# Projecting and splitting Q and K one block earlier: new order of the shared-PSUM stages, a two-slot `xt`, and a re-ordered SP queue for storing and placing the parts

A Trainium2 kernel in raw Bass, reviewed for correctness before it was run.

## The reference

~~~python
import numpy as np
import jax
import jax.numpy as jnp
def _softmax(x, axis=-1):
    return jax.nn.softmax(x, axis=axis)
def _gelu(x):
    return jax.nn.gelu(x, approximate=True)
def _silu(x):
    return jax.nn.silu(x)
def _sigmoid(x):
    return jax.nn.sigmoid(x)
def _layernorm(x, axis=-1, eps=1e-05):
    m = jnp.mean(x, axis=axis, keepdims=True)
    v = jnp.var(x, axis=axis, keepdims=True)
    return (x - m) / jnp.sqrt(v + eps)
def _scatter_add(tgt, idx, src, axis=0):
    return tgt.at[idx].add(src)
def _segment_sum(src, seg, n):
    return jax.ops.segment_sum(src, seg, n)
kernel_name = 'mk_seq_postln_d1_jaxref_r8_4d3ddc'
def setup_inputs(seed: int=0):
    np.random.seed(seed)
    _w = jnp.asarray
    def _L0_attn_setup():
        import jax, jax.numpy as jnp
        import numpy as np
        B, S, D_IN, D_OUT, H = (2, 256, 128, 128, 16)
        HD = D_OUT // H
        key = jax.random.key(seed)
        ks = jax.random.split(key, 6)
        x = jax.random.normal(ks[0], (B, S, D_IN), jnp.float32)
        Wq = jax.random.normal(ks[1], (D_IN, D_OUT), jnp.float32) * 0.02
        Wk = jax.random.normal(ks[2], (D_IN, D_OUT), jnp.float32) * 0.02
        Wv = jax.random.normal(ks[3], (D_IN, D_OUT), jnp.float32) * 0.02
        Wo = jax.random.normal(ks[4], (D_OUT, D_OUT), jnp.float32) * 0.02
        bo = jax.random.normal(ks[5], (D_OUT,), jnp.float32) * 0.02
        return {'x': x, 'Wq': Wq, 'Wk': Wk, 'Wv': Wv, 'Wo': Wo, 'bo': bo}
    _L0_attn_in = _L0_attn_setup()
    def _L0_ffn_setup():
        import jax, jax.numpy as jnp
        import numpy as np
        B, N, D, E, MULT = (4, 256, 128, 8, 4)
        F = D * MULT
        def _top2_gate(xn, Wg):
            logits = jnp.einsum('bnd,ed->bne', xn, Wg)
            probs = jax.nn.softmax(logits, axis=-1)
            top1 = jnp.argmax(probs, axis=-1)
            t1v = jnp.take_along_axis(probs, top1[..., None], axis=-1)[..., 0]
            masked = jnp.where(jax.nn.one_hot(top1, probs.shape[-1], dtype=bool), -jnp.inf, probs)
            top2 = jnp.argmax(masked, axis=-1)
            t2v = jnp.take_along_axis(masked, top2[..., None], axis=-1)[..., 0]
            denom = t1v + t2v + 1e-09
            combine = jnp.stack([t1v / denom, t2v / denom], axis=-1)
            idx = jnp.stack([top1, top2], axis=-1)
            return (combine, idx)
        key = jax.random.key(seed)
        ks = jax.random.split(key, 8)
        s_in = 1.0 / np.sqrt(D)
        s_hid = 1.0 / np.sqrt(F)
        return {'x': jax.random.normal(ks[0], (B, N, D), dtype=jnp.float32), 'gamma': jnp.ones((D,), dtype=jnp.float32), 'beta': jnp.zeros((D,), dtype=jnp.float32), 'Wg': jax.random.normal(ks[1], (E, D), dtype=jnp.float32) * s_in, 'W1': jax.random.normal(ks[2], (E, D, F), dtype=jnp.float32) * s_in, 'b1': jax.random.normal(ks[3], (E, F), dtype=jnp.float32) * 0.01, 'W2': jax.random.normal(ks[4], (E, F, D), dtype=jnp.float32) * s_hid, 'b2': jax.random.normal(ks[5], (E, D), dtype=jnp.float32) * 0.01}
    _L0_ffn_in = _L0_ffn_setup()
    _d = {'L0_attn_x': _L0_attn_in['x'], 'L0_attn_Wq': _L0_attn_in['Wq'], 'L0_attn_Wk': _L0_attn_in['Wk'], 'L0_attn_Wv': _L0_attn_in['Wv'], 'L0_attn_Wo': _L0_attn_in['Wo'], 'L0_attn_bo': _L0_attn_in['bo'], 'L0_ffn_gamma': _L0_ffn_in['gamma'], 'L0_ffn_beta': _L0_ffn_in['beta'], 'L0_ffn_Wg': _L0_ffn_in['Wg'], 'L0_ffn_W1': _L0_ffn_in['W1'], 'L0_ffn_b1': _L0_ffn_in['b1'], 'L0_ffn_W2': _L0_ffn_in['W2'], 'L0_ffn_b2': _L0_ffn_in['b2']}
    _x0 = _d['L0_attn_x']
    _d['L0_attn_x'] = jax.random.normal(jax.random.fold_in(jax.random.key(seed), 1), (16, 512, 128), dtype=_x0.dtype)
    del _x0
    return _d
def reference(L0_attn_x, L0_attn_Wq, L0_attn_Wk, L0_attn_Wv, L0_attn_Wo, L0_attn_bo, L0_ffn_gamma, L0_ffn_beta, L0_ffn_Wg, L0_ffn_W1, L0_ffn_b1, L0_ffn_W2, L0_ffn_b2):
    def _L0_attn_ref(x, Wq, Wk, Wv, Wo, bo):
        import jax, jax.numpy as jnp
        import numpy as np
        B, S, D_IN, D_OUT, H = (2, 256, 128, 128, 16)
        HD = D_OUT // H
        b, s, _ = x.shape
        def to_heads(t):
            return t.reshape(b, s, H, HD).transpose(0, 2, 1, 3)
        Q = to_heads(x @ Wq)
        K = to_heads(x @ Wk)
        V = to_heads(x @ Wv)
        scale = 1.0 / jnp.sqrt(jnp.asarray(HD, x.dtype))
        scores = jnp.einsum('bhqd,bhkd->bhqk', Q, K) * scale
        causal_mask = jnp.triu(jnp.ones((s, s), dtype=bool), k=1)
        scores = jnp.where(causal_mask, jnp.asarray(-1000000.0, scores.dtype), scores)
        weights = jax.nn.softmax(scores, axis=-1)
        attn = jnp.einsum('bhqk,bhkd->bhqd', weights, V)
        attn = attn.reshape(b, s, D_OUT)
        return attn @ Wo + bo
    def _L0_ffn_ref(x, gamma, beta, Wg, W1, b1, W2, b2):
        import jax, jax.numpy as jnp
        import numpy as np
        B, N, D, E, MULT = (4, 256, 128, 8, 4)
        F = D * MULT
        def _top2_gate(xn, Wg):
            logits = jnp.einsum('bnd,ed->bne', xn, Wg)
            probs = jax.nn.softmax(logits, axis=-1)
            top1 = jnp.argmax(probs, axis=-1)
            t1v = jnp.take_along_axis(probs, top1[..., None], axis=-1)[..., 0]
            masked = jnp.where(jax.nn.one_hot(top1, probs.shape[-1], dtype=bool), -jnp.inf, probs)
            top2 = jnp.argmax(masked, axis=-1)
            t2v = jnp.take_along_axis(masked, top2[..., None], axis=-1)[..., 0]
            denom = t1v + t2v + 1e-09
            combine = jnp.stack([t1v / denom, t2v / denom], axis=-1)
            idx = jnp.stack([top1, top2], axis=-1)
            return (combine, idx)
        residual = x
        mu = jnp.mean(x, axis=-1, keepdims=True)
        var = jnp.mean(jnp.square(x - mu), axis=-1, keepdims=True)
        xn = (x - mu) / jnp.sqrt(var + 1e-05) * gamma + beta
        combine, idx = _top2_gate(xn, Wg)
        n_expert = Wg.shape[0]
        onehot = jax.nn.one_hot(idx, n_expert, dtype=x.dtype)
        gates = jnp.einsum('bns,bnse->ebn', combine, onehot)
        def body(acc, params):
            w1, b1e, w2, b2e, g = params
            h = jax.nn.gelu(jnp.einsum('bnd,df->bnf', xn, w1) + b1e, approximate=True)
            y = jnp.einsum('bnf,fd->bnd', h, w2) + b2e
            return (acc + g[..., None] * y, None)
        out, _ = jax.lax.scan(body, jnp.zeros_like(x), (W1, b1, W2, b2, gates))
        return residual + out
    x = L0_attn_x
    x = _layernorm(x + _L0_attn_ref(x, L0_attn_Wq, L0_attn_Wk, L0_attn_Wv, L0_attn_Wo, L0_attn_bo), axis=-1)
    x = _layernorm(x + _L0_ffn_ref(x, L0_ffn_gamma, L0_ffn_beta, L0_ffn_Wg, L0_ffn_W1, L0_ffn_b1, L0_ffn_W2, L0_ffn_b2), axis=-1)
    return x
_drawn_inputs = setup_inputs
def setup_inputs(seed=0):
    import zlib
    import numpy as np
    out = dict(_drawn_inputs(seed))
    spreads = {'L0_ffn_gamma': (1.0, 0.2), 'L0_ffn_beta': (0.0, 0.1)}
    factors = {'L0_attn_Wq': 8.0,
     'L0_attn_Wk': 8.0,
     'L0_attn_Wv': 4.989,
     'L0_attn_Wo': 4.59,
     'L0_ffn_b1': 22.705,
     'L0_ffn_b2': 8.0}
    for name, (base, spread) in spreads.items():
        noise = np.random.default_rng([zlib.crc32(name.encode()), seed]).standard_normal(out[name].shape)
        drawn = base * np.exp(spread * noise) if base else spread * noise
        out[name] = jnp.asarray(drawn.astype(out[name].dtype))
    for name, factor in factors.items():
        out[name] = (out[name] * factor).astype(out[name].dtype)
    return out
~~~

## The kernel before

This version passed the check below.

Parts that the change does not touch are left out, as marked.

~~~python
from contextlib import ExitStack
import math
import concourse.bass as bass
from concourse import mybir
F32 = mybir.dt.float32
F32R = mybir.dt.float32r
BF16 = mybir.dt.bfloat16
I32 = mybir.dt.int32
ALU = mybir.AluOpType
ACT = mybir.ActivationFunctionType
AX = mybir.AxisListType
P = 128
HD = 8
EPS = 1e-5
NEG = -1.0e30
SKIP = 1 << 24
ROW = 132
class At:
    def __init__(self, value, parity, loop):
        self.value, self.parity, self.loop = value, parity % 2, loop
    def plus(self, k):
        return At(self.value + k, self.parity + k, self.loop)
# ... lines 23 to 34 left out
def build_program(nc, x, wq, wk, wv, wo, bo, gamma, beta, wg, w1, b1, w2, b2, out):
    NB, S, D = x.shape
    E, _, F = w1.shape
    NH = D // HD
    QB = S // P
    FC = F // P
    T = NB * S
    TOPK = 2
    FIRST = (0, NB - 4, NB)
    SEG = [(FIRST[k + 1] - FIRST[k]) * S for k in range(2)]
    REG = [n + P for n in SEG]
    BASE = [0, E * REG[0] + E * P]
    TILES = [n * TOPK // P + E for n in SEG]
    TILE0 = [0, TILES[0]]
    NT = sum(TILES)
    PAIRS = 3 * NH - 5
    SCALE = float(HD) ** -0.5
    GH = 4
    UNITS = 3 * NH // 2
    AUNITS = 3 * NH // 2
    ROUTE = 18
    RING = 12
    WEIGHTS = 6
# ... lines 58 to 60 left out
    rows_d = nc.dram_tensor("rows_d", (BASE[1] + E * REG[1] + E * P, ROW), F32, kind="Internal").ap()
    y_d = nc.dram_tensor("y_d", (T * TOPK, D), F32, kind="Internal").ap()
    qk_d = nc.dram_tensor("qk_d", (2, 2, NH // 2, 2 * HD, 8, S), BF16, kind="Internal").ap()
    w1_d = nc.dram_tensor("w1_d", (E, P, F), F32, kind="Internal").ap()
    w2_d = nc.dram_tensor("w2_d", (E, F, D), F32, kind="Internal").ap()
    att_d = nc.dram_tensor("att_d", (16, HD, NH, S // 16), F32, kind="Internal").ap()
    x2_d = nc.dram_tensor("x2_d", (NB, P, QB * D), F32, kind="Internal").ap()
    with ExitStack() as ctx:
        def sb(name, shape, dt=F32):
            return ctx.enter_context(nc.sbuf_tensor(name, shape, dt))
        def pb(name, shape):
            return ctx.enter_context(nc.psum_tensor(name, shape, F32))
        sems = {}
        def sem(name):
            if name not in sems:
                sems[name] = ctx.enter_context(nc.semaphore(name))
            return sems[name]
        kside = sb("kside", [P, 2, NH // 2, S], BF16)
        qarea = sb("qarea", [P, 18, S], BF16)
        qodd = sb("qodd", [P, NH // 2, S], BF16)
        qside = [qarea[:, 0:8], qodd]
        qparts, kparts = qarea[:, 8:11], qarea[:, 11:14]
        left = qarea[:, 14:18].rearrange("p r n -> p (r n)").bitcast(F32).rearrange("p (w n) -> p w n", w=2)
        probs = sb("probs", [P, 4, 6 * S])
        vpad = sb("vpad", [P, 2, QB, NH, 32])
        xin = sb("xin", [P, 2, QB, D])
        xbo = sb("xbo", [P, 2, QB, D])
        xt = sb("xt", [P, S])
        ucp = sb("ucp", [P, S])
        urec = sb("urec", [P, QB, 8])
        att = sb("att", [P, QB, D])
        attt = sb("attt", [P, S])
        rows16 = sb("rows16", [P, S])
        ysum = sb("ysum", [P, QB, D])
        x2 = sb("x2", [P, QB, D])
        xc = sb("xc", [P, QB, D])
        xn = sb("xn", [P, 2, QB, TOPK, ROW])
# ... lines 98 to 100 left out
        mt = sb("mt", [4 * GH, S], BF16)
        wq_s, wk_s, wv_s, wo_s = (sb(n, [P, D]) for n in ("wq_s", "wk_s", "wv_s", "wo_s"))
        wgt = sb("wgt", [P, E])
        bo_b, gam_b, bet_b = (sb(n, [P, D]) for n in ("bo_b", "gam_b", "bet_b"))
# ... lines 105 to 159 left out
        ps_v = pb("ps_v", [P, 512])
        ps_m = pb("ps_m", [P, 512])
        QSTART = [0, P, 2 * P, 3 * P]
        def of_unit(m, u):
            if u < 2:
                return probs[:, m % 4, 0:4 * S].rearrange("p (s n) -> p s n", s=2)[:, :, u * S:u * S + S - u * P]
            return probs[:, m % 4, 4 * S:6 * S].rearrange("p (s n) -> p s n", s=2)[:, :, 0:3 * P]
        def of_block(h, kb):
            c = (h % 2 * 2 + kb) * S if kb < 2 else (4 + h % 2) * S + (kb - 2) * 2 * P
            return probs[:, h // 2 % 4, c:c + S - kb * P]
        def diagonals(m, k):
            step = (S, 2 * P)[k]
            return probs[:, m % 4, 4 * S * k:4 * S * k + 4 * step].rearrange("p (a n) -> p a n", a=4)[:, :, 0:P]
        PER = {"xT": 1, "qT": 1, "kT": 1, "v": 1, "mT": 4, "uT": 2, "aT": 1, "wo": 1, "nT": 1}
        MISC = {1: ("mT", 0, 1), 2: ("qT", 1, 0), 4: ("v", 1, 0),
                5: ("mT", 0, 2), 6: ("uT", -1, 1), 8: ("aT", -1, 0), 9: ("mT", 0, 3), 10: ("nT", -2, 0),
                11: ("xT", 2, 0), 12: ("wo", -1, 0), 13: ("mT", 1, 0), 14: ("uT", 0, 0), 15: ("kT", 2, 0)}
        LG_STEP, RK_STEP = 12, 4
        def spare_of(b, back):
            if not b.loop and b.value + back >= NB:
                return ps_m[:, 0:(QB + 1) * E]
            return ring[:, 0, 0, 3 * P:3 * P + (QB + 1) * E]
        IN_TURN = [MISC[h] for h in sorted(MISC)]
        HALF = P // 2
        SPARE, MSTEP = 6, 16
        PARTS = ((slice(0, 3), slice(3, 5), slice(5, 6)), (slice(1, 6, 2), slice(0, 5, 4), slice(2, 3)))
        def ready(stage):
            return sem("ready_" + stage)
        def freed(stage):
            return sem("freed_" + stage)
        def iterations(eng, body, first=-1):
            for i in range(first, NB + 3):
                body(At(i, i, False))
        ONE_BANK = 2 * PAIRS + 2
# ... lines 194 to 203 left out
        STEPS = range(2 * PAIRS, LAST0 + LAST_STEP * NB + LAST_PARTS)
# ... lines 205 to 219 left out
        def load_heads(queue, t, w, done):
            for k in range(2):
                for p2 in range(2):
                    n = (8 * k + 4 * p2) * HD
                    of = w[:, 64 * k:64 * k + 64].rearrange("r (j p d) -> r p j d", j=GH, p=2)[:, p2]
                    queue.dma_start(t[:, n:n + GH * HD].rearrange("r (j d) -> r j d", j=GH), of).then_inc(
                        sem(done), 16)
        def fill_rows(sp, par):
            for what in range(2):
                sp.dma_start(qk_d[par, what].rearrange("m y k n -> (m y) k n")[:, SPARE:SPARE + 2],
                             fill[:, :] if what else across(fill[:, 1], 2)).then_inc(sem(f"filled{par}"), 16)
        def store_side(sp, b, what, part):
            name = "qk"[what]
            if part == 0:
                need(sp, sem(name + "_high"), 1, b, 1, sem("sp_passed"))
                need(sp, sem(name + "_placed0"), 16, b, -16, sem("sp_passed"))
                need(sp, sem(name + "_placed1"), 16, b, -16, sem("sp_passed"))
            else:
                need(sp, sem(name + "_parts"), 2, b, part, sem("sp_passed"))
            to = qk_d[b.parity, what].rearrange("m y k n -> (m y) k n")[:, PARTS[what][part]]
            of = (qparts, kparts)[what][:, part]
            sp.dma_start(to, of.unsqueeze(1).broadcast_to([P, 3 - part, S])).then_inc(sem(f"{name}_stored{part}"), 16)
        def place_side(sp, b, what):
            name = "qk"[what]
            if b.value < 2:
                sp.wait_ge(sem(f"filled{b.parity}"), 16 * 2)
            for part in range(3):
                need(sp, sem(f"{name}_stored{part}"), 16, b, 16, sem("sp_passed"))
            to = kside[:, b.parity] if what else qside[b.parity]
            of = qk_d[b.parity, what].rearrange("m y k n -> (y k) m n")
            for k in range(2):
                sp.dma_start(to[:, 4 * k:4 * k + 4], of[:, 4 * k:4 * k + 4]).then_inc(sem(f"{name}_placed{k}"), 16)
        def body_sp(sp, i):
            nxt, prev, ahead = i.plus(1), i.plus(-1), i.plus(2)
            if ahead.exists(NB):
                need(sp, sem("xbo_ready"), 1, i, 1, sem("sp_passed"))
                need(sp, ready("xT"), 1, i, 1, sem("sp_passed"))
                sp.dma_start(xin[:, ahead.parity], x_rows[bass.ds(ahead.value * S, S), :].rearrange(
                    "(i p) d -> p i d", p=P)).then_inc(sem(f"x_in{ahead.parity}"), 16)
            if nxt.exists(NB):
                first = not i.loop and i.value < 0
                for part in range(3):
                    store_side(sp, nxt, 1, part)
                need(sp, sem("scores_ready"), UNITS, i, 0, sem("sp_passed"))
                place_side(sp, nxt, 1)
                if not first:
                    for part in range(3):
                        store_side(sp, nxt, 0, part)
                    place_side(sp, nxt, 0)
            if i.loop or i.value < NB:
                store_attention(sp, prev)
                load_attention(sp, prev)
                store_x2(sp, prev.plus(-1))
        def store_x2(sp, b):
            if not b.exists(NB):
                return
            need(sp, sem("x2_ready"), 1, b, 1, sem("sp_passed"))
            sp.dma_start(x2_d[bass.ds(b.value, 1)].rearrange("a p n -> (a p) n"),
                         x2[:, :, :].rearrange("p q d -> p (q d)")).then_inc(sem("x2_stored"), 16)
        def store_attention(sp, b):
            if not b.exists(NB):
                return
            need(sp, freed("aT"), 1, b, 1, sem("sp_passed"))
            need(sp, sem("rows16_in"), 16, b, 0, sem("sp_passed"))
            sp.dma_start(att_d.rearrange("r d h o -> (d h) r o"),
                         attt[:, :].rearrange("p (r o) -> p r o", r=16)).then_inc(sem("att_stored"), 16)
        def load_attention(sp, b):
            if not b.exists(NB):
                return
            need(sp, sem("att_stored"), 16, b, 16, sem("sp_passed"))
            need(sp, ready("wo"), 1, b, 0, sem("sp_passed"))
            sp.dma_start(rows16[:, :], att_d.rearrange("r d h o -> (r d) (h o)")).then_inc(sem("rows16_in"), 16)
        block = ctx.enter_context(nc.Block())
        @block.sync
        def _(sp):
            sp.dma_start(xin[:, 0], x_rows[0:S, :].rearrange("(i p) d -> p i d", p=P)).then_inc(sem("x_in0"), 16)
            load_heads(sp, wk_s, wk, "wk_in")
            sp.wait_ge(sem("fill_set"), 2)
            fill_rows(sp, 0)
            load_heads(sp, wv_s, wv, "wv_in")
            sp.dma_start(wo_s[:], wo).then_inc(sem("weights_in"), 16)
            body_sp(sp, At(-1, 1, False))
            fill_rows(sp, 1)
            for t, w in ((bo_b, bo), (gam_b, gamma), (bet_b, beta)):
                sp.dma_start(t[:], w.unsqueeze(0).broadcast_to([P, D])).then_inc(sem("weights_in"), 16)
            sp.dma_start(wgt[:, :], wg.rearrange("e d -> d e"),
                         allow_slow_non_contiguous=True).then_inc(sem("weights_in"), 16)
            sp.dma_start(b1_r[:, :], b1.rearrange("e (c p) -> (e c) p", p=P)).then_inc(sem("weights_in"), 16)
            sp.wait_ge(sem("zrow_ready"), 1)
            for k in range(2):
                for e in range(E):
                    row = BASE[k] + E * REG[k] + e * P
                    sp.dma_start(rows_d[row:row + P, :], zrow[:, :]).then_inc(sem("pad_tiles"), 16)
            sp.dma_start(w1_d, w1).then_inc(sem("experts_out"), 16)
            sp.dma_start(w2_d, w2).then_inc(sem("experts_out"), 16)
            def load_experts(part):
                if part == 0:
                    sp.wait_ge(sem("experts_out"), 16 * 2)
                    for e in range(E):
                        sp.wait_ge(sem("scores_ready"), UNITS * (NB - 1) + e)
                        sp.dma_start(w1_s[:, e], w1_d[e]).then_inc(sem("experts_in"), 16)
                    sp.wait_ge(sem("xbo_ready"), NB)
                    sp.wait_ge(ready("xT"), NB)
                    sp.dma_start(b2_b, b2.unsqueeze(0).broadcast_to([P, E, D])).then_inc(sem("experts_in"), 16)
                else:
# ... lines 325 to 331 left out
            def pad_ends(k):
                sp.wait_ge(sem("ends_ready"), k + 1)
                for e in range(E):
                    row = sp.value_load(cnt_i[0:1, k, 2, e:e + 1], min_val=BASE[k],
                                        max_val=BASE[k] + E * REG[k] - P)
                    sp.dma_start(rows_d[bass.ds(row, P), :], zrow[:, :]).then_inc(sem("pad_tiles"), 16)
            def load_tile(m):
                if m >= NT:
# ... lines 340 to 347 left out
                row = sp.value_load(plan_i[0:1, 0, m:m + 1], min_val=0, max_val=BASE[1] + E * REG[1] + E * P - P)
                sp.dma_start(xs[:, m % RING, :], rows_d[bass.ds(row, P), :]).then_inc(sem(f"tile_in{m % RING}"), 16)
            AHEAD = 8
            def body(i):
# ... lines 352 to 404 left out
        def _(pool):
# ... lines 406 to 433 left out
            pool.affine_select(out=lowerb[:], in_=lowerb[:], pattern=[[-1, P]], compare_op=ALU.is_ge,
                               fill=1.0, base=0, channel_multiplier=1).then_inc(sem("consts"), 1)
            def low_parts(b, what):
                name = "qk"[what]
                parts = (qparts, kparts)[what]
                need(pool, freed(name + "T"), 1, b, 1)
                need(pool, sem(name + "_stored1"), 16, b, 0)
                pool.tensor_copy(parts[:, 1], left[:, what]).then_inc(sem(name + "_parts"), 1)
                need(pool, sem(name + "_parts"), 2, b, 1)
                need(pool, sem(name + "_stored2"), 16, b, 0)
                pool.tensor_tensor(parts[:, 2], left[:, what], parts[:, 1], ALU.subtract).then_inc(
                    sem(name + "_parts"), 1)
            for what in (1, 0):
# ... lines 447 to 469 left out
            def body(i):
                nxt, prev, rb, late = i.plus(1), i.plus(-1), i.plus(-2), i.plus(-3)
                for h in range(NH):
                    if i.exists(NB):
                        need(pool, sem("exp_done"), UNITS, i, 3 * (h // 2) + 2 + h % 2, sem("pool_passed"))
                        diag = diagonals(h // 2, h % 2)
                        pool.affine_select(out=diag, in_=diag, pattern=[[0, 4], [1, P]],
                                           compare_op=ALU.is_ge, fill=0.0, base=0,
                                           channel_multiplier=-1).then_inc(sem("masked"), 1)
                    if nxt.exists(NB) and nxt.value > 0 and h in (0, 3):
                        low_parts(nxt, int(h == 0))
                    if rb.exists(NB) and 7 <= h <= 9:
                        make_rows(pool, rb, h - 7)
                    if late.exists(NB) and 6 <= h <= 13:
                        q, k = (h - 6) // 2, (h - 6) % 2
                        if h == 6:
                            need(pool, sem("rows_sent"), 16 * TOPK * QB, late, 0, sem("pool_passed"))
                            need(pool, sem("slot_ready"), 1, late, 1, sem("pool_passed"))
                            need(pool, sem("xn_ready"), 1, late, 1, sem("pool_passed"))
                        pool.indirect_dma_start(
                            rows_d, bass.IndirectOffsetOnAxis(ap=slot[:, late.parity, k, q:q + 1], axis=0),
                            xn[:, late.parity, q, k, :], None).then_inc(sem("rows_sent"), 16)
                    if nxt.exists(NB) and h == 15:
                        need(pool, freed("wo"), 1, prev, 1, sem("pool_passed"))
                        need(pool, sem(f"x_in{nxt.parity}"), 8, nxt, 16 - 8 * nxt.parity, sem("pool_passed"))
                        if not i.loop and i.value < 0:
                            pool.wait_ge(sem("weights_in"), 16 * WEIGHTS)
                        pool.tensor_tensor(xbo[:, nxt.parity], xin[:, nxt.parity], across(bo_b[:], QB),
                                           ALU.add).then_inc(sem("xbo_ready"), 1)
                    if prev.exists(NB) and h == 14:
                        need(pool, sem("x2_ready"), 1, prev, 0, sem("pool_passed"))
# ... lines 501 to 504 left out
            def send(n):
# ... lines 506 to 508 left out
                pool.indirect_dma_start(
                    y_d, bass.IndirectOffsetOnAxis(ap=xs[:, n % RING, D:D + 1].bitcast(I32), axis=0),
                    ys[:, n % RING, :], None, bounds_check=T * TOPK - 1,
                    oob_is_err=False).then_inc(sem(f"sent{n % RING}"), 16)
            def rstd(pool, b):
                need(pool, sem("var"), 1, b, 1, sem("pool_passed"))
# ... lines 515 to 531 left out
            def make_rows(pool, b, part):
# ... lines 533 to 535 left out
                if part == 1:
                    need(pool, ready("nT"), 1, b.plus(-1), 0, sem("pool_passed"))
                    pool.tensor_copy(xn[:, b.parity, :, :, D].bitcast(I32), dest[:]).then_inc(sem("xn_steps"), 1)
                    need(pool, sem("xn_steps"), 4, b, 2, sem("pool_passed"))
                    pool.tensor_tensor(xn[:, b.parity, :, 0, 0:D], xc[:], across(bet_b[:], QB),
                                       ALU.add).then_inc(sem("xn_steps"), 1)
                    pool.tensor_scalar(dest[:], dest[:], float(TOPK * S), None, ALU.add).then_inc(sem("xn_steps"), 1)
                if part == 2:
                    need(pool, sem("xn_steps"), 4, b, 4, sem("pool_passed"))
                    pool.tensor_copy(xn[:, b.parity, :, 1, 0:D], xn[:, b.parity, :, 0, 0:D]).then_inc(
                        sem("xn_ready"), 1)
            iterations(pool, body)
# ... lines 548 to 571 left out
        def _(act):
            load_heads(act, wq_s, wq, "wq_in")
            def body(i):
                nxt, prev, rb = i.plus(1), i.plus(-1), i.plus(-2)
                for h in range(NH):
# ... lines 577 to 580 left out
                    for u in range(3):
# ... lines 582 to 592 left out
                        if u != 1 and h in (1, 5, 9, 11) and rb.exists(NB):
# ... lines 594 to 598 left out
                            second = h < 9
                            normalize(rb, int(second), 2 * (h in (5, 11)) + u // 2, xc if second else x2,
                                      "xc_ready" if second else "x2_ready")
                        if u == 2 and h == 8 and prev.exists(NB):
                            copy_attention(act, prev)
                        if u == 2 and h % 4 == 1:
                            copy_max(act, *((i, 1), (i, 2), (i, 3), (nxt, 0))[h // 4])
                        if u == 1:
                            middle(act, h, i, nxt, prev, rb)
                            if h % 4 == 2:
                                place_max(act, *((i, 1), (i, 2), (i, 3), (nxt, 0))[h // 4])
                        if u != 1:
                            for n in expert_steps(i, h)[u // 2:u // 2 + 1]:
                                hidden(n)
            def place_first_q(act, b):
                for part in range(3):
                    store_side(act, b, 0, part)
                place_side(act, b, 0)
            def copy_v(act, b):
                need(act, ready("v"), 1, b, 1)
                need(act, sem("pv_done"), 4, b.plus(-1), 0)
                if not b.loop and b.value == 0:
                    act.wait_ge(sem("vpad_set"), 1)
                of = ps_m[:].rearrange("p (a g j d) -> p a g j d", a=2 * QB, g=2, j=GH)
                to = vpad[:, b.parity].rearrange("p b (k g j) c -> p (b k) g j c", k=2, g=2)
                nc.scalar.activation(to[:, :, 0, :, 0:HD], of[:, :, 0], ACT.Copy)
                nc.scalar.activation(to[:, :, 1, :, 16:16 + HD], of[:, :, 1], ACT.Copy).then_inc(freed("v"), 1)
            def normalize(b, which, q, dst, done):
                ins = nc.scalar.activation(dst[:, q, :], ysum[:, q, :], ACT.Identity,
# ... lines 628 to 630 left out
            def copy_u(act, b, k):
                need(act, sem("pv_done"), 4, b, 2 * k + 2)
                need(act, ready("uT"), 2, b, k)
                nc.scalar.activation(ucp[:], ps_v[:], ACT.Copy).then_inc(sem("u_copied"), 1)
            def copy_max(act, b, g):
                if not b.exists(NB):
                    return
                need(act, ready("mT"), 4, b, g + 1)
                need(act, sem("max_placed"), 64, b, 16 * g)
                nc.scalar.activation(mt[:], ps_m[0:4 * GH, :], ACT.Copy).then_inc(freed("mT"), 1)
            def copy_x(act, b):
                need(act, ready("xT"), 1, b, 1)
                need(act, ready("v"), 1, b, 0)
                nc.scalar.activation(xt[:], ps_m[:], ACT.Copy).then_inc(freed("xT"), 1)
            def first_part(act, b, what):
                name = "qk"[what]
                need(act, ready(name + "T"), 1, b, 1)
                need(act, sem(name + "_stored0"), 16, b, 0)
                need(act, sem(name + "_parts"), 2, b, 0)
                nc.scalar.activation((qparts, kparts)[what][:, 0], ps_m[:], ACT.Copy).then_inc(sem(name + "_high"), 1)
            def middle(act, h, i, nxt, prev, rb):
                if h == 0 and nxt.value == 0:
                    copy_x(act, nxt)
                    first_part(act, nxt, 1)
                if h == 2 and nxt.exists(NB):
                    first_part(act, nxt, 0)
                    if nxt.value == 0:
                        place_first_q(act, nxt)
                if h == 11 and i.plus(2).exists(NB):
                    copy_x(act, i.plus(2))
                if h == 15 and i.plus(2).exists(NB):
                    first_part(act, i.plus(2), 1)
                if rb.exists(NB):
                    if h == 10:
                        need(act, ready("nT"), 1, rb, 1)
                        need(act, ready("lg"), 1, rb, 0)
                        nc.scalar.activation(xnt[:], ps_m[:], ACT.Copy).then_inc(freed("nT"), 1)
                    if h == 15:
                        need(act, sem("route"), ROUTE, rb, 2)
                        nc.scalar.activation(terms[:, :, 0:E], rt[:, 1], ACT.Exp, bias=tiny[:, :]).then_inc(
                            sem("gate_exp"), 1)
                if h == 1 and i.plus(-3).exists(NB):
                    need(act, sem("route"), ROUTE, i.plus(-3), 7)
                    nc.scalar.activation(terms[:, :, E], rv[:, 3], ACT.Exp).then_inc(sem("gate_exp"), 1)
            def copy_attention(act, prev):
                need(act, ready("aT"), 1, prev, 1)
                need(act, sem("att_stored"), 16, prev, 0)
                nc.scalar.activation(attt[:], ps_m[:], ACT.Copy).then_inc(freed("aT"), 1)
            def hidden(n):
                if n >= NT:
# ... lines 681 to 714 left out
        def _(pe):
            turn = {}
            def misc(i, name, off, place):
                b = i.plus(off)
                if not b.exists(NB):
                    return
                at = IN_TURN.index((name, off, place))
                for back in range(1, len(IN_TURN)):
                    n2, off2, place2 = IN_TURN[(at - back) % len(IN_TURN)]
                    b2_ = i.plus(off2 - (1 if at - back < 0 else 0))
                    if b2_.exists(NB):
                        need(pe, freed(n2), PER[n2], b2_, place2 + 1)
                        break
                if not i.loop and i.value >= NB and (name, i.value) in (("uT", NB), ("nT", NB + 1)):
                    pe.wait_ge(sem("route"), ROUTE * (i.value - 3) + 17)
                stages[name](b, place).then_inc(ready(name), 1)
            def tr(src):
                for q in range(QB):
                    ins = pe.transpose(ps_m[:, q * P:(q + 1) * P], src(q), ident[:])
                return ins
            def st_xT(b, place):
                need(pe, sem(f"x_in{b.parity}"), 8, b, 16 - 8 * b.parity)
                return tr(lambda q: xin[:, b.parity, q, :])
            def st_kT(b, place):
                need(pe, freed("xT"), 1, b, 1)
                if not b.loop and b.value == 0:
                    pe.wait_ge(sem("wk_in"), 16 * 4)
                return pe.matmul(ps_m[:], wk_s[:], xt[:], start=True, stop=True)
            def st_qT(b, place):
                if not b.loop and b.value == 0:
                    pe.wait_ge(sem("wq_in"), 16 * 4)
                return pe.matmul(ps_m[:], wq_s[:], xt[:], start=True, stop=True)
            def st_v(b, place):
                if not b.loop and b.value == 0:
                    pe.wait_ge(sem("wv_in"), 16 * 4)
                for q in range(QB):
                    ins = pe.matmul(ps_m[:, q * P:(q + 1) * P], xt[:, q * P:(q + 1) * P], wv_s[:],
                                    start=True, stop=True)
                return ins
            def st_mT(b, g):
                need(pe, sem("max_split"), 8, b, 2 * g + 2)
                for q in range(QB):
                    ins = pe.matmul(ps_m[0:4 * GH, q * P:(q + 1) * P],
                                    mhl[:, q].rearrange("p a b c -> p (a b c)"), identb[:], start=True, stop=True)
                return ins
            def st_uT(b, k):
                need(pe, sem("u_copied"), 2, b, k + 1)
                return tr(lambda q: ucp[:, q * P:(q + 1) * P])
            def st_aT(b, place):
                need(pe, freed("uT"), 2, b, 2)
                to = ps_m[:].rearrange("p (r o) -> p o r", r=16)
                for q in range(QB):
# ... lines 767 to 780 left out
            def spare(i, mb, h):
# ... lines 782 to 788 left out
                if not i.loop and i.value >= NB:
                    if h == LG_STEP and i.value == NB:
                        pe.wait_ge(freed("wo"), NB)
                    elif h == RK_STEP and i.value == NB:
                        pe.wait_ge(freed("uT"), 2 * NB - 1)
                    elif h == RK_STEP:
                        pe.wait_ge(freed("lg"), b.value + 1)
                if h == LG_STEP:
                    need(pe, freed("nT"), 1, b, 1)
                    need(pe, sem("route"), ROUTE, b.plus(-1), 17)
                    in_spare = spare_of(b, 2)
                    for q in range(QB):
                        ins = pe.matmul(in_spare[:, q * E:(q + 1) * E], xnt[:, q * P:(q + 1) * P],
                                        wgt[:], start=True, stop=True)
                    ins.then_inc(ready("lg"), 1)
                    return
                need(pe, sem("route"), ROUTE, b, 12)
# ... lines 806 to 808 left out
                for s in range(QB):
                    ins = pe.matmul(in_spare[:, (s + 1) * E:].rearrange("p (a e) -> p a e", e=E), onesb[:],
                                    across(onehot[:, s, :], QB - s), start=False, stop=(s == QB - 1))
                ins.then_inc(ready("rk"), 1)
            stages = dict(xT=st_xT, qT=st_qT, kT=st_kT, v=st_v, mT=st_mT, uT=st_uT, aT=st_aT, wo=st_wo,
                          nT=st_nT)
# ... lines 815 to 877 left out
            def values(b, g, kbs):
# ... lines 879 to 886 left out
                for kb in kbs:
                    for j in range(GH):
                        h = GH * g + j
                        ins = pe.matmul(ps_v[32 * j:32 * j + 32, kb * P:S], vpad[:, b.parity, kb, h, :],
                                        of_block(h, kb),
                                        start=(g % 2 == 0 and kb == 0), stop=(g % 2 == 1 and kb == kbs[-1] == 2),
                                        skip_group_check=True)
                if kbs[-1] == 2:
                    ins.then_inc(sem("pv_done"), 1)
            pe.wait_ge(sem("ident_ready"), 1)
            misc(At(-2, 0, False), "xT", 2, 0)
            misc(At(-2, 0, False), "kT", 2, 0)
            def body(i):
                for h in range(NH):
                    mb, mg = (i, h // 4 + 2) if h < 8 else (i.plus(1), h // 4 - 2)
                    mu = 6 * mg + 3 * (h % 4 // 2)
                    scores(i, h // 2, 2 if h % 2 else 0)
                    maxima(mb, mu + (2 if h % 2 else 0), i, h)
                    if h in MISC:
                        misc(i, *MISC[h])
                    for n in expert_steps(i, h)[:1]:
                        if n == 0:
# ... lines 909 to 970 left out
        def _(dve):
# ... lines 972 to 986 left out
            def split_max(b, g, low):
# ... lines 988 to 993 left out
                else:
                    need(dve, sem("max_split"), 8, b, 2 * g + 1)
                    nc.vector.tensor_tensor(mhl_of(1), negmax[:, g % 2].rearrange("p q (e f) -> p q e f", e=2),
                                            mhl_of(0), ALU.subtract).then_inc(sem("max_split"), 1)
            def second_part(b, what):
                name = "qk"[what]
                need(dve, sem(name + "_high"), 1, b, 1)
                nc.vector.tensor_tensor(left[:, what], ps_m[:], (qparts, kparts)[what][:, 0],
                                        ALU.subtract).then_inc(freed(name + "T"), 1)
            def divide(b, k, second):
                of = ps_m[:].rearrange("p (q a c) -> p q a c", q=QB, c=16)
                if not second:
                    need(dve, ready("uT"), 2, b, k + 1)
                    nc.vector.reciprocal(urec[:], of[:, :, :, 8]).then_inc(sem("recip"), 1)
                else:
                    need(dve, sem("recip"), 2, b, k + 1)
                    need(dve, ready("aT"), 1, b, 0)
                    nc.vector.tensor_tensor(att[:, :, :].rearrange("p q (d a) -> p q a d", d=HD)[:, :, 8 * k:8 * k + 8, :],
                                            of[:, :, :, 0:HD], along(urec[:], HD), ALU.mult).then_inc(freed("uT"), 1)
            def statistics(b):
                for q in range(QB):
# ... lines 1015 to 1021 left out
            V = nc.vector
# ... lines 1023 to 1027 left out
            ROUTING = [
# ... lines 1029 to 1068 left out
            def rows_of(b):
# ... lines 1070 to 1072 left out
                with nc.allow_low_precision(reason="row numbers, whole and under 2**24"):
                    V.tensor_reduce(slot[:, b.parity, 0], p1, AX.X, ALU.add)
                    V.tensor_reduce(slot[:, b.parity, 1], p2, AX.X, ALU.add).then_inc(sem("slot_ready"), 1)
            def body(i):
                nxt, prev, rb, late = i.plus(1), i.plus(-1), i.plus(-2), i.plus(-3)
                for h in range(NH):
# ... lines 1079 to 1081 left out
                    for half in range(2):
# ... lines 1083 to 1085 left out
                        if at == 2 * LG_STEP + 1 and rb.exists(NB):
                            need(dve, ready("lg"), 1, rb, 1)
                            V.tensor_copy(lg[:], spare_of(rb, 2)[:, 0:QB * E].rearrange(
                                "p (q e) -> p q e", e=E)).then_inc(freed("lg"), 1)
                        if at == 2 * RK_STEP + 1:
                            if not i.loop and late.value == FIRST[1]:
# ... lines 1092 to 1100 left out
                        if h % 4 == 0 and not half:
                            split_max(gb, gg, True)
                        if at >= 26:
                            route(rb, at - 26)
                        if at < 9:
                            route(late, 6 + at)
                        if at == 10:
                            route(late, 17)
                        if at == 11:
                            rows_of(late)
                        if nxt.exists(NB):
                            if at == 0:
                                second_part(nxt, 1)
                            if at == 5:
                                second_part(nxt, 0)
                        if prev.exists(NB):
                            if at == 13:
                                divide(prev, 1, False)
                                divide(prev, 1, True)
                            if at == 24:
                                need(dve, ready("wo"), 1, prev, 1)
                                need(dve, sem("xbo_ready"), 1, prev, 1)
                                need(dve, sem("x2_ready"), 1, prev, 0)
                                V.tensor_tensor(ysum[:], ps_m[:].rearrange("p (q d) -> p q d", q=QB),
                                                xbo[:, prev.parity], ALU.add).then_inc(freed("wo"), 1)
                            if at == 26:
                                need(dve, freed("wo"), 1, prev, 1)
                                statistics(prev)
                            if at == 27:
# ... lines 1130 to 1196 left out
            def weights(n):
# ... lines 1198 to 1200 left out
                V.tensor_copy(w1_t[:, n % 2, :],
                              w1_s[:, bass.ds(e, 1), :].rearrange("p a f -> p (a f)")).then_inc(sem("w1_ready"), 1)
            def turned(n):
                dve.wait_ge(sem("tile_turned"), n + 1)
# ... lines 1205 to 1263 left out
def kernel(**inputs):
# ... lines 1265 to 1271 left out
    args = [nc.dram_tensor(n, arrays[n].shape, mybir.dt.from_np(arrays[n].dtype), kind="ExternalInput").ap()
            for n in names]
    out = nc.dram_tensor("out", arrays[names[0]].shape, F32, kind="ExternalOutput").ap()
# ... lines 1275 to 1277 left out
~~~

## The change

The change takes the Q and K preparation off the critical stretch before a block's scores. The x transpose, both projections and the three-way bf16 split for block i+2 now run in iteration i, with `xt` held in two slots because V of block i+1 is still taken from the other one. The SP queue then has the next block's parts already in DRAM, so it can place K and Q halves in the order k0, q0, k1, q1 as soon as the scores of block i-1 are done. The first two blocks are handled in the prologue.

~~~diff
--- before.py
+++ after.py
@@ -84,9 +84,9 @@
         probs = sb("probs", [P, 4, 6 * S])
         vpad = sb("vpad", [P, 2, QB, NH, 32])
         xin = sb("xin", [P, 2, QB, D])
         xbo = sb("xbo", [P, 2, QB, D])
-        xt = sb("xt", [P, S])
+        xt = sb("xt", [P, 2, S])
         ucp = sb("ucp", [P, S])
         urec = sb("urec", [P, QB, 8])
         att = sb("att", [P, QB, D])
         attt = sb("attt", [P, S])
@@ -170,11 +170,11 @@
         def diagonals(m, k):
             step = (S, 2 * P)[k]
             return probs[:, m % 4, 4 * S * k:4 * S * k + 4 * step].rearrange("p (a n) -> p a n", a=4)[:, :, 0:P]
         PER = {"xT": 1, "qT": 1, "kT": 1, "v": 1, "mT": 4, "uT": 2, "aT": 1, "wo": 1, "nT": 1}
-        MISC = {1: ("mT", 0, 1), 2: ("qT", 1, 0), 4: ("v", 1, 0),
-                5: ("mT", 0, 2), 6: ("uT", -1, 1), 8: ("aT", -1, 0), 9: ("mT", 0, 3), 10: ("nT", -2, 0),
-                11: ("xT", 2, 0), 12: ("wo", -1, 0), 13: ("mT", 1, 0), 14: ("uT", 0, 0), 15: ("kT", 2, 0)}
+        MISC = {1: ("mT", 0, 1), 2: ("xT", 2, 0), 3: ("kT", 2, 0), 4: ("v", 1, 0), 5: ("mT", 0, 2), 6: ("uT", -1, 1),
+                8: ("aT", -1, 0), 9: ("mT", 0, 3), 10: ("nT", -2, 0), 11: ("qT", 2, 0), 12: ("wo", -1, 0),
+                13: ("mT", 1, 0), 14: ("uT", 0, 0)}
         LG_STEP, RK_STEP = 12, 4
         def spare_of(b, back):
             if not b.loop and b.value + back >= NB:
                 return ps_m[:, 0:(QB + 1) * E]
@@ -238,39 +238,44 @@
                 need(sp, sem(name + "_parts"), 2, b, part, sem("sp_passed"))
             to = qk_d[b.parity, what].rearrange("m y k n -> (m y) k n")[:, PARTS[what][part]]
             of = (qparts, kparts)[what][:, part]
             sp.dma_start(to, of.unsqueeze(1).broadcast_to([P, 3 - part, S])).then_inc(sem(f"{name}_stored{part}"), 16)
-        def place_side(sp, b, what):
+        def place_side(sp, b, what, k):
             name = "qk"[what]
             if b.value < 2:
                 sp.wait_ge(sem(f"filled{b.parity}"), 16 * 2)
             for part in range(3):
                 need(sp, sem(f"{name}_stored{part}"), 16, b, 16, sem("sp_passed"))
             to = kside[:, b.parity] if what else qside[b.parity]
             of = qk_d[b.parity, what].rearrange("m y k n -> (y k) m n")
-            for k in range(2):
-                sp.dma_start(to[:, 4 * k:4 * k + 4], of[:, 4 * k:4 * k + 4]).then_inc(sem(f"{name}_placed{k}"), 16)
+            sp.dma_start(to[:, 4 * k:4 * k + 4], of[:, 4 * k:4 * k + 4]).then_inc(sem(f"{name}_placed{k}"), 16)
+        def load_x(sp, i):
+            b = i.plus(2)
+            if not b.exists(NB):
+                return
+            need(sp, sem("xbo_ready"), 1, i, 1, sem("sp_passed"))
+            need(sp, ready("xT"), 1, i, 1, sem("sp_passed"))
+            sp.dma_start(xin[:, b.parity], x_rows[bass.ds(b.value * S, S), :].rearrange(
+                "(i p) d -> p i d", p=P)).then_inc(sem(f"x_in{b.parity}"), 16)
+        def store_parts(sp, b, what):
+            if not b.exists(NB):
+                return
+            for part in range(3):
+                store_side(sp, b, what, part)
         def body_sp(sp, i):
             nxt, prev, ahead = i.plus(1), i.plus(-1), i.plus(2)
-            if ahead.exists(NB):
-                need(sp, sem("xbo_ready"), 1, i, 1, sem("sp_passed"))
-                need(sp, ready("xT"), 1, i, 1, sem("sp_passed"))
-                sp.dma_start(xin[:, ahead.parity], x_rows[bass.ds(ahead.value * S, S), :].rearrange(
-                    "(i p) d -> p i d", p=P)).then_inc(sem(f"x_in{ahead.parity}"), 16)
+            load_x(sp, i)
             if nxt.exists(NB):
-                first = not i.loop and i.value < 0
-                for part in range(3):
-                    store_side(sp, nxt, 1, part)
                 need(sp, sem("scores_ready"), UNITS, i, 0, sem("sp_passed"))
-                place_side(sp, nxt, 1)
-                if not first:
-                    for part in range(3):
-                        store_side(sp, nxt, 0, part)
-                    place_side(sp, nxt, 0)
-            if i.loop or i.value < NB:
+                for k in range(2):
+                    for what in (1, 0):
+                        place_side(sp, nxt, what, k)
+            store_parts(sp, ahead, 1)
+            if i.value < NB:
                 store_attention(sp, prev)
                 load_attention(sp, prev)
                 store_x2(sp, prev.plus(-1))
+            store_parts(sp, ahead, 0)
         def store_x2(sp, b):
             if not b.exists(NB):
                 return
             need(sp, sem("x2_ready"), 1, b, 1, sem("sp_passed"))
@@ -297,15 +302,20 @@
             sp.wait_ge(sem("fill_set"), 2)
             fill_rows(sp, 0)
             load_heads(sp, wv_s, wv, "wv_in")
             sp.dma_start(wo_s[:], wo).then_inc(sem("weights_in"), 16)
-            body_sp(sp, At(-1, 1, False))
+            load_x(sp, At(-1, 1, False))
+            store_parts(sp, At(0, 0, False), 1)
+            for k in range(2):
+                place_side(sp, At(0, 0, False), 1, k)
             fill_rows(sp, 1)
             for t, w in ((bo_b, bo), (gam_b, gamma), (bet_b, beta)):
                 sp.dma_start(t[:], w.unsqueeze(0).broadcast_to([P, D])).then_inc(sem("weights_in"), 16)
             sp.dma_start(wgt[:, :], wg.rearrange("e d -> d e"),
                          allow_slow_non_contiguous=True).then_inc(sem("weights_in"), 16)
             sp.dma_start(b1_r[:, :], b1.rearrange("e (c p) -> (e c) p", p=P)).then_inc(sem("weights_in"), 16)
+            store_parts(sp, At(1, 1, False), 1)
+            store_parts(sp, At(1, 1, False), 0)
             sp.wait_ge(sem("zrow_ready"), 1)
             for k in range(2):
                 for e in range(E):
                     row = BASE[k] + E * REG[k] + e * P
@@ -475,10 +485,10 @@
                         diag = diagonals(h // 2, h % 2)
                         pool.affine_select(out=diag, in_=diag, pattern=[[0, 4], [1, P]],
                                            compare_op=ALU.is_ge, fill=0.0, base=0,
                                            channel_multiplier=-1).then_inc(sem("masked"), 1)
-                    if nxt.exists(NB) and nxt.value > 0 and h in (0, 3):
-                        low_parts(nxt, int(h == 0))
+                    if i.plus(2).exists(NB) and h in (4, 12):
+                        low_parts(i.plus(2), int(h == 4))
                     if rb.exists(NB) and 7 <= h <= 9:
                         make_rows(pool, rb, h - 7)
                     if late.exists(NB) and 6 <= h <= 13:
                         q, k = (h - 6) // 2, (h - 6) % 2
@@ -610,11 +620,11 @@
                         if u != 1:
                             for n in expert_steps(i, h)[u // 2:u // 2 + 1]:
                                 hidden(n)
             def place_first_q(act, b):
-                for part in range(3):
-                    store_side(act, b, 0, part)
-                place_side(act, b, 0)
+                store_parts(act, b, 0)
+                for k in range(2):
+                    place_side(act, b, 0, k)
             def copy_v(act, b):
                 need(act, ready("v"), 1, b, 1)
                 need(act, sem("pv_done"), 4, b.plus(-1), 0)
                 if not b.loop and b.value == 0:
@@ -639,28 +649,28 @@
                 need(act, sem("max_placed"), 64, b, 16 * g)
                 nc.scalar.activation(mt[:], ps_m[0:4 * GH, :], ACT.Copy).then_inc(freed("mT"), 1)
             def copy_x(act, b):
                 need(act, ready("xT"), 1, b, 1)
-                need(act, ready("v"), 1, b, 0)
-                nc.scalar.activation(xt[:], ps_m[:], ACT.Copy).then_inc(freed("xT"), 1)
+                need(act, ready("v"), 1, b, -1)
+                nc.scalar.activation(xt[:, b.parity], ps_m[:], ACT.Copy).then_inc(freed("xT"), 1)
             def first_part(act, b, what):
                 name = "qk"[what]
                 need(act, ready(name + "T"), 1, b, 1)
                 need(act, sem(name + "_stored0"), 16, b, 0)
                 need(act, sem(name + "_parts"), 2, b, 0)
                 nc.scalar.activation((qparts, kparts)[what][:, 0], ps_m[:], ACT.Copy).then_inc(sem(name + "_high"), 1)
             def middle(act, h, i, nxt, prev, rb):
+                ahead = i.plus(2)
                 if h == 0 and nxt.value == 0:
                     copy_x(act, nxt)
                     first_part(act, nxt, 1)
-                if h == 2 and nxt.exists(NB):
                     first_part(act, nxt, 0)
-                    if nxt.value == 0:
-                        place_first_q(act, nxt)
-                if h == 11 and i.plus(2).exists(NB):
-                    copy_x(act, i.plus(2))
-                if h == 15 and i.plus(2).exists(NB):
-                    first_part(act, i.plus(2), 1)
+                    place_first_q(act, nxt)
+                if ahead.exists(NB):
+                    if h == 2:
+                        copy_x(act, ahead)
+                    if h in (3, 11):
+                        first_part(act, ahead, int(h == 3))
                 if rb.exists(NB):
                     if h == 10:
                         need(act, ready("nT"), 1, rb, 1)
                         need(act, ready("lg"), 1, rb, 0)
@@ -738,18 +748,18 @@
             def st_kT(b, place):
                 need(pe, freed("xT"), 1, b, 1)
                 if not b.loop and b.value == 0:
                     pe.wait_ge(sem("wk_in"), 16 * 4)
-                return pe.matmul(ps_m[:], wk_s[:], xt[:], start=True, stop=True)
+                return pe.matmul(ps_m[:], wk_s[:], xt[:, b.parity], start=True, stop=True)
             def st_qT(b, place):
                 if not b.loop and b.value == 0:
                     pe.wait_ge(sem("wq_in"), 16 * 4)
-                return pe.matmul(ps_m[:], wq_s[:], xt[:], start=True, stop=True)
+                return pe.matmul(ps_m[:], wq_s[:], xt[:, b.parity], start=True, stop=True)
             def st_v(b, place):
                 if not b.loop and b.value == 0:
                     pe.wait_ge(sem("wv_in"), 16 * 4)
                 for q in range(QB):
-                    ins = pe.matmul(ps_m[:, q * P:(q + 1) * P], xt[:, q * P:(q + 1) * P], wv_s[:],
+                    ins = pe.matmul(ps_m[:, q * P:(q + 1) * P], xt[:, b.parity, q * P:(q + 1) * P], wv_s[:],
                                     start=True, stop=True)
                 return ins
             def st_mT(b, g):
                 need(pe, sem("max_split"), 8, b, 2 * g + 2)
@@ -895,8 +905,9 @@
                     ins.then_inc(sem("pv_done"), 1)
             pe.wait_ge(sem("ident_ready"), 1)
             misc(At(-2, 0, False), "xT", 2, 0)
             misc(At(-2, 0, False), "kT", 2, 0)
+            misc(At(-2, 0, False), "qT", 2, 0)
             def body(i):
                 for h in range(NH):
                     mb, mg = (i, h // 4 + 2) if h < 8 else (i.plus(1), h // 4 - 2)
                     mu = 6 * mg + 3 * (h % 4 // 2)
@@ -1107,13 +1118,13 @@
                         if at == 10:
                             route(late, 17)
                         if at == 11:
                             rows_of(late)
-                        if nxt.exists(NB):
-                            if at == 0:
-                                second_part(nxt, 1)
-                            if at == 5:
-                                second_part(nxt, 0)
+                        if at == 0 and nxt.value == 0:
+                            second_part(nxt, 1)
+                            second_part(nxt, 0)
+                        if i.plus(2).exists(NB) and at in (7, 23):
+                            second_part(i.plus(2), int(at == 7))
                         if prev.exists(NB):
                             if at == 13:
                                 divide(prev, 1, False)
                                 divide(prev, 1, True)
~~~

## The check

The check is the build for the chip, then a run in the instruction-level simulator with its race detector on. The run must end, and the outputs must be finite and agree with the reference within bounds. The ways it can end:

A. it passes
B. a data race: two accesses to the same memory (SBUF, PSUM or DRAM) that nothing orders, a PSUM bank conflict among them
C. a semaphore race: a wait that different increments can meet, or an increment or clear that is not ordered with a wait and can change what the wait sees
D. deadlock or hang: instructions wait on each other for ever, whether the build finds the cycle, the simulator stops, or the run times out
E. NaN or inf turns up in an output or on the way
F. wrong values: finite, but they differ from the reference by more than the check allows
G. a read of memory that was never written or still holds another tile's data, or an access out of bounds
H. the build refuses the kernel: no space, an operand or instruction that the hardware rules do not allow, or a check of the builder such as low-precision accumulation
I. the chip stops the program with an error

## The review, before the run

Notation: iteration i, NB = 16, 24 score units per block. `need(e, s, n, b, k)` is read as a wait for s >= n*b + k. Its body and those of `maxima` and `scores` are not shown.

**ps_m turns.** The new order is mT, xT, kT, v, mT, uT, aT, mT, nT, qT, wo, mT, uT.
- `misc` waits for `freed` of the nearest earlier stage that exists.
- Prologue: xT(0), kT(0), qT(0) chain through freed xT and freed kT. Then xT(1) waits freed qT >= 1 and v(0) waits freed kT >= 2.
- Tail: at i = 14, v(15) falls back to mT(14,1) and wo(13) to nT(12). Safe.

**xt.** `copy_x(b)` overwrites the slot of b-2. Its last reader is v(b-2), and `need(act, ready("v"), 1, b, -1)` waits for exactly that. kT and qT of b-2 come earlier on PE. Safe.

**parts and left.** `first_part` waits stored0 >= 16b and parts >= 2b. `low_parts` waits stored1 and stored2 >= 16b. The stores of b-1 were issued at the end of the previous `body_sp`. Block 0 is stored by ACT for q and by SP for k, and each later store on those semaphores follows through `q_high` or `q_parts`. Safe.

**x_in.** `load_x` waits `xbo_ready` and `ready("xT")` for block i, the two readers of the slot. Safe.

**Deadlock.**
- PE xT(i+2) at h=2 needs `load_x(i)`, which needs the pool's h=15 of i-1. Nothing there appears to need PE past h=2 of i.
- kT at h=3 is freed by DVE at 7 before v at h=4. qT at h=11 is freed at 23 before wo at h=12.
- SP's `store_x2` needs ACT h=11 u=2, which needs no later SP work. No cycle found.

**Space.** `xt` grows by 2 KiB per partition. The visible SBUF tensors come to about 145 KiB, with the expert buffers hidden. Probably fits.

**k_placed1 and q_placed1: the least trusted place.** Each has one semaphore for all blocks, not one per parity. Two DMAs in flight on one semaphore make an intermediate count ambiguous; the Trainium skill's DMA page says such a wait can pass before the earlier transfer has landed, and that one queue does not order completions. So place(i) half 1 must be known complete before place(i+1) half 1 is issued.

- Half 0: `maxima` for block i, units 0 to 11, runs in iteration i-1 from h=8. `scores_ready >= 24*i` therefore comes after PE's wait on placed0 for block i. At i = 0 the q_parts chain does the same.
- Half 1: the split into placed0 and placed1 suggests that PE first waits on placed1 at unit 12, which is h=0 of iteration i. The last score of block i-1, at h=15 of i-1, comes before that.
- The old code closed this gap indirectly. `low_parts(nxt, 1)` ran at pool h=0 of iteration i, after the mask that needs `exp_done >= 24*i + 2`. That put PE past the unit-12 wait before SP could store and place K of i+1.
- The new code makes those parts in iteration i-1. SP's remaining gates before `place_side(sp, nxt, what, k)` are xbo_ready >= i+1, ready("xT") >= i+1, the filled count for blocks 0 and 1, the stored counts and scores_ready >= 24*i. None covers placed1 of block i for q at i = 0, where ACT placed block 0.

Numbers at i = 0: place(0,k,1) takes k_placed1 to 16. SP may issue place(1,k,1), which takes it to 32, with no wait on k_placed1 for the first. PE at h=0 waits for 16. SP itself, in `store_side(sp, At(2), 1, 0)`, also waits for 16, now with place(1) just issued. The matching waits on q_placed1 can be met by a mixture of the two DMAs. For q the first comes from the ACT queue and the second from SP.

Timing makes wrong data unlikely, since place(i) is a whole iteration older, but a happens-before detector should object. The parity and ring-slot semaphores elsewhere (`x_in{parity}`, `tile_in{m % RING}`) fit a check of that strictness. The doubt is whether hidden `maxima` waits for both halves at unit 0.

**Numerics.** The same operations run on the same operands, only earlier.

Chances: A 0.29, B 0.08, C 0.49, D 0.06, E 0.01, F 0.03, G 0.01, H 0.03, I 0.00

Forecast: C

## The result

The version failed with a semaphore race.

~~~text
SemaphoreRace: SP (I-142) increments semaphore 120:q_placed1 from 16 to 32 and is not ordered after PE (I-13502)'s wait for it >= 16, which can be met by Activation (I-5854) (incremented it to 16) and also by this update: on hardware the wait may pass after either.
~~~

## The repair

A later version passed the same check. Against the failing version:

~~~diff
--- before.py
+++ after.py
@@ -239,18 +239,19 @@
             to = qk_d[b.parity, what].rearrange("m y k n -> (m y) k n")[:, PARTS[what][part]]
             of = (qparts, kparts)[what][:, part]
             sp.dma_start(to, of.unsqueeze(1).broadcast_to([P, 3 - part, S])).then_inc(sem(f"{name}_stored{part}"), 16)
         def place_side(sp, b, what, k):
             name = "qk"[what]
             if b.value < 2:
                 sp.wait_ge(sem(f"filled{b.parity}"), 16 * 2)
             for part in range(3):
                 need(sp, sem(f"{name}_stored{part}"), 16, b, 16, sem("sp_passed"))
+            need(sp, sem(f"{name}_placed{k}"), 16, b, 0, sem("sp_passed"))
             to = kside[:, b.parity] if what else qside[b.parity]
             of = qk_d[b.parity, what].rearrange("m y k n -> (y k) m n")
             sp.dma_start(to[:, 4 * k:4 * k + 4], of[:, 4 * k:4 * k + 4]).then_inc(sem(f"{name}_placed{k}"), 16)
         def load_x(sp, i):
             b = i.plus(2)
             if not b.exists(NB):
                 return
             need(sp, sem("xbo_ready"), 1, i, 1, sem("sp_passed"))
             need(sp, ready("xT"), 1, i, 1, sem("sp_passed"))
~~~

## Why

**The fault.** `q_placed1` is one semaphore for all blocks. Each block adds 16 to it, in the last line of `place_side`:

`sp.dma_start(to[:, 4 * k:4 * k + 4], of[:, 4 * k:4 * k + 4]).then_inc(sem(f"{name}_placed{k}"), 16)`

The values in the message therefore identify the blocks. The step to 16 is block 0, placed from the Activation queue by `place_first_q`. The step from 16 to 32 is block 1, placed by SP. PE's wait for 16 asks whether half 1 of Q for block 0 is in `qside[0]`.

**How the two came to overlap.** In `body_sp` at i = 0, what stands before block 1's half-1 Q placement is:
- `load_x`, which waits `xbo_ready` >= 1 and `ready("xT")` >= 1;
- `need(sp, sem("scores_ready"), UNITS, i, 0, sem("sp_passed"))`, which is 24 * 0 = 0 and holds back nothing;
- `filled1` and the stored counts of block 1, waited for in `place_side`.

None of these waits for block 0's half 1 to be placed. The wait in `store_side` does not either. It asks for 16*b - 16, which is 0 for block 1 and covers only blocks up to b - 2.

**Why the version before was ordered.** There Q of block i+1 was projected by PE at h = 2 of iteration i and its low parts were made by the pool at h = 3. SP could not place it until those had run.

By the `mu` formula, `maxima` units 12 to 23 of block i come at h = 0 to 7 of iteration i, starting with unit 12 at h = 0. At three units per head pair, unit 12 is the first to use head pairs 4 and up, which are half 1. If PE waits for half 1 there, its wait came before the projection, and so before SP's second increment.

The change moves qT to `11: ("qT", 2, 0)` and the low parts to h = 12, both in iteration i - 1. Block 1 can then be ready before PE reaches h = 0 of iteration 0, and the indirect order is lost.

**The repair.** It adds one line to `place_side`:

`need(sp, sem(f"{name}_placed{k}"), 16, b, 0, sem("sp_passed"))`

For b = 1 SP waits until `q_placed1` is 16 before it issues the placement that leads to 32. Block 1's increments can then no longer help to fill block 0's count. PE may still wait after the count has reached 32, but block 0 has landed by then. This does not order SP after PE's wait. It removes the second way of meeting that wait, so it cures the ambiguity and does not merely silence the check. For b = 0 the wait is for 0 and does nothing.

The diff holds no other changed line. The same line also covers `k_placed0`, `k_placed1` and `q_placed0`.

**Not settled.** The PE lines that wait on `placed0` and `placed1` are left out, so their exact step is inferred. The run names only `q_placed1`. Whether `k_placed1`, whose increments both come from SP, would have been reported next is not run. Nor is a repair that guards half 1 alone.

## On a chip

It could do harm: the Trainium skill's page "DMA: Bandwidth & Descriptors" says that with two DMAs in flight on one semaphore, a wait can pass before the earlier one has fully landed, and PE would then read an incomplete half of `qside[0]`. In this code block 0's placement is issued most of an iteration before block 1's, so the overlap looks unlikely, but nothing in the printed lines of the failing version rules it out. No run on a chip is shown.

## The review in hindsight

The review forecast C and named the cause. The deciding step was to list SP's remaining gates and compare them with the earlier block's count: "None covers placed1 of block i." It also saw why the version before was safe: the low parts were made late enough to put PE past its wait. It separated half 0, which it found still ordered through `scores_ready` and the `q_parts` chain, from half 1, which was not.

Its worked example used `k_placed1`. The tool reported `q_placed1`, with Activation making the first increment and SP the second. The review had that pair in one sentence: "For q the first comes from the ACT queue and the second from SP." The doubt it left, whether the hidden waits take both halves at unit 0, could not be closed from the printed lines.

## What to carry to other kernels

When work is moved to an earlier trip, list the waits that used to stand between two increments of the same semaphore, including the indirect ones through other engines, and check that one is left. Where some wait asks for the earlier value, a semaphore that counts DMAs of successive blocks needs the earlier count complete before the next DMA on it is issued; otherwise that wait can be met by a mixture of both. Check the first trip with numbers, since a gate such as 24 * i is zero there. The issuing queue can keep the two increments apart by waiting for the earlier count; whether the destination may be overwritten yet is a separate check.
